# Cross-attention kernel: packing of the query operand, start-up of the value operand over four PSUM banks, and step order on the engines

A Trainium2 kernel in raw Bass, reviewed for correctness before it was run.

## The reference

~~~python
import numpy as np
import jax
import jax.numpy as jnp
def _softmax(x, axis=-1):
    return jax.nn.softmax(x, axis=axis)
def _gelu(x):
    return jax.nn.gelu(x, approximate=True)
def _silu(x):
    return jax.nn.silu(x)
def _sigmoid(x):
    return jax.nn.sigmoid(x)
def _layernorm(x, axis=-1, eps=1e-05):
    m = jnp.mean(x, axis=axis, keepdims=True)
    v = jnp.var(x, axis=axis, keepdims=True)
    return (x - m) / jnp.sqrt(v + eps)
def _scatter_add(tgt, idx, src, axis=0):
    return tgt.at[idx].add(src)
def _segment_sum(src, seg, n):
    return jax.ops.segment_sum(src, seg, n)
kernel_name = 'mk_xattn_seq_d1_seqx_r2_015b94'
def setup_inputs(seed: int=0):
    np.random.seed(seed)
    _w = jnp.asarray
    def _rec_inputs():
        import jax
        import jax.numpy as jnp
        _rk = jax.random.key(seed)
        x = -0.0001108 + 0.9999 * jax.random.normal(jax.random.fold_in(_rk, 1), (2, 2048, 640), jnp.float32)
        _lenS = 2048 - jax.random.randint(jax.random.fold_in(_rk, 7), (2,), 0, max(1, 2048 // 4) + 1, jnp.int32)
        _lenS2 = 77 - jax.random.randint(jax.random.fold_in(_rk, 8), (2,), 0, max(1, 77 // 4) + 1, jnp.int32)
        _ctx_2048P = jax.random.normal(jax.random.fold_in(_rk, 11), (2, 16, 1024), jnp.float32)
        _ctx_2048c = jax.random.dirichlet(jax.random.fold_in(_rk, 511), 0.3 * jnp.ones((16,), jnp.float32), (2, 77))
        _ctx_2048t = jnp.einsum('bsk,bkd->bsd', _ctx_2048c, _ctx_2048P)
        _ctx_2048t = _ctx_2048t * jax.lax.rsqrt(jnp.mean(jnp.square(_ctx_2048t)) + 1e-12) * 0.953939
        ctx_2048 = -0.000395056 + 1.00006 * (_ctx_2048t + 0.3 * jax.random.normal(jax.random.fold_in(_rk, 611), (2, 77, 1024), jnp.float32))
        return (x, ctx_2048)
    x, ctx_2048 = _rec_inputs()
    def _L0_xattn_setup():
        import jax, jax.numpy as jnp
        import numpy as np
        NUM_HEADS = 20
        TEXT_LEN = 77
        IP_SCALE = 1.0
        def _attend(q, k, v, sm_scale):
            scores = jnp.einsum('bhsd,bhld->bhsl', q, k) * sm_scale
            probs = jax.nn.softmax(scores, axis=-1)
            return jnp.einsum('bhsl,bhld->bhsd', probs, v)
        def _split_heads(x, h):
            b, s, c = x.shape
            return x.reshape(b, s, h, c // h).transpose(0, 2, 1, 3)
        def _merge_heads(x):
            b, h, s, d = x.shape
            return x.transpose(0, 2, 1, 3).reshape(b, s, h * d)
        key = jax.random.key(seed)
        ks = jax.random.split(key, 8)
        B, S, C, CC, L = (8, 2048, 640, 1024, TEXT_LEN + 4)
        sd_q = 1.0 / np.sqrt(C)
        sd_kv = 1.0 / np.sqrt(CC)
        return {'hidden_states': jax.random.normal(ks[0], (B, S, C), jnp.float32), 'encoder_hidden_states': jax.random.normal(ks[1], (B, L, CC), jnp.float32), 'Wq': jax.random.normal(ks[2], (C, C), jnp.float32) * sd_q, 'Wk': jax.random.normal(ks[3], (C, CC), jnp.float32) * sd_kv, 'Wv': jax.random.normal(ks[4], (C, CC), jnp.float32) * sd_kv, 'Wk_ip': jax.random.normal(ks[5], (C, CC), jnp.float32) * sd_kv, 'Wv_ip': jax.random.normal(ks[6], (C, CC), jnp.float32) * sd_kv, 'Wo': jax.random.normal(ks[7], (C, C), jnp.float32) * sd_q, 'bo': jnp.zeros((C,), jnp.float32)}
    _L0_xattn_all = _L0_xattn_setup()
    _L0_xattn_in = {k: v for k, v in _L0_xattn_all.items() if k in ('Wq', 'Wk', 'Wv', 'Wk_ip', 'Wv_ip', 'Wo', 'bo')}
    del _L0_xattn_all
    return {'x': x, 'ctx_2048': ctx_2048, 'L0_xattn_Wq': _L0_xattn_in['Wq'], 'L0_xattn_Wk': _L0_xattn_in['Wk'], 'L0_xattn_Wv': _L0_xattn_in['Wv'], 'L0_xattn_Wk_ip': _L0_xattn_in['Wk_ip'], 'L0_xattn_Wv_ip': _L0_xattn_in['Wv_ip'], 'L0_xattn_Wo': _L0_xattn_in['Wo'], 'L0_xattn_bo': _L0_xattn_in['bo']}
def reference(x, ctx_2048, L0_xattn_Wq, L0_xattn_Wk, L0_xattn_Wv, L0_xattn_Wk_ip, L0_xattn_Wv_ip, L0_xattn_Wo, L0_xattn_bo):
    import jax
    import jax.numpy as jnp
    def _L0_xattn_ref(hidden_states, encoder_hidden_states, Wq, Wk, Wv, Wk_ip, Wv_ip, Wo, bo):
        import jax, jax.numpy as jnp
        import numpy as np
        NUM_HEADS = 20
        TEXT_LEN = 77
        IP_SCALE = 1.0
        def _attend(q, k, v, sm_scale):
            scores = jnp.einsum('bhsd,bhld->bhsl', q, k) * sm_scale
            probs = jax.nn.softmax(scores, axis=-1)
            return jnp.einsum('bhsl,bhld->bhsd', probs, v)
        def _split_heads(x, h):
            b, s, c = x.shape
            return x.reshape(b, s, h, c // h).transpose(0, 2, 1, 3)
        def _merge_heads(x):
            b, h, s, d = x.shape
            return x.transpose(0, 2, 1, 3).reshape(b, s, h * d)
        residual = hidden_states
        B, S, C = hidden_states.shape
        H = NUM_HEADS
        D = C // H
        sm_scale = 1.0 / jnp.sqrt(jnp.asarray(D, hidden_states.dtype))
        text = encoder_hidden_states[:, :TEXT_LEN, :]
        ip = encoder_hidden_states[:, TEXT_LEN:, :]
        q = _split_heads(hidden_states @ Wq.T, H)
        k = _split_heads(text @ Wk.T, H)
        v = _split_heads(text @ Wv.T, H)
        out_text = _merge_heads(_attend(q, k, v, sm_scale))
        k_ip = _split_heads(ip @ Wk_ip.T, H)
        v_ip = _split_heads(ip @ Wv_ip.T, H)
        out_ip = _merge_heads(_attend(q, k_ip, v_ip, sm_scale))
        out = out_text + IP_SCALE * out_ip
        out = out @ Wo.T + bo
        return out + residual
    x = _L0_xattn_ref(x, ctx_2048, L0_xattn_Wq, L0_xattn_Wk, L0_xattn_Wv, L0_xattn_Wk_ip, L0_xattn_Wv_ip, L0_xattn_Wo, L0_xattn_bo)
    return x
_drawn_inputs = setup_inputs
def setup_inputs(seed=0):
    import zlib
    import numpy as np
    out = dict(_drawn_inputs(seed))
    spreads = {'L0_xattn_bo': (0.0, 0.1)}
    factors = {}
    for name, (base, spread) in spreads.items():
        noise = np.random.default_rng([zlib.crc32(name.encode()), seed]).standard_normal(out[name].shape)
        drawn = base * np.exp(spread * noise) if base else spread * noise
        out[name] = jnp.asarray(drawn.astype(out[name].dtype))
    for name, factor in factors.items():
        out[name] = (out[name] * factor).astype(out[name].dtype)
    return out
~~~

## The kernel before

This version failed with a data race:

~~~text
PsumBankConflict: PSUM bank conflict (core 0): DVE READ(ps_q) and the earlier Activation READ(ps_q) both use PSUM bank 0, partitions 0-31, and nothing orders them: the earlier instruction is Activation instruction #12 and engine DVE is only synchronized with Activation instructions through #11. Two engines may not access one 2048-byte PSUM bank within the same 32-partition quadrant at the same time, reads included and whether or not their bytes overlap (here partitions 0-31 on Activation and 0-127 on DVE): the bank is one single-ported RAM per partition and the hardware does not arbitrate. On trn2 the NEFF runs to completion and NRT reports TRAINIUM_NC_ERROR_TYPE_PSUM_COLLISION (NRT_EXEC_COMPLETED_WITH_ERR, code 1004), a colliding read can return corrupted data and a colliding Activation or DVE write is mostly dropped; measured for every pairing of a PE write, an Activation read or write and a DVE read or write in one block, clean across quadrants and across banks. Order the two with a semaphore wait, or put them on different banks. (neuron-cc's scheduler fences such pairs, in a pass concourse does not run; Tile serializes the accesses to each PSUM bank.)
Prior Instruction I-1271 : ACT TensorCopy out=[dt.float32r@q_packed_set:[[6144, 32], [1, 512]]] in=[dt.float32@ps_q_set:[[512, 32], [1, 512]]]  update:S[packhi_done]++1
[cut]
~~~

~~~python
import numpy as np
from contextlib import ExitStack
import concourse.bass as bass
from concourse import mybir
F32 = mybir.dt.float32
F32R = mybir.dt.float32r
F16 = mybir.dt.float16
ALU = mybir.AluOpType
ACT = mybir.ActivationFunctionType
AX_X = mybir.AxisListType.X
HEADS = 20
P = 128
TB = 512
MM32 = 3
def xattn_kernel(nc, x, ctx, wq, wk, wv, wo, bo, out):
    NB, _, G, _ = x.shape
    C = G * P
    HG = HEADS // G
    D = C // HEADS
    CC = ctx.shape[1]
    BL = ctx.shape[2]
    B = 2
    L = BL // B
    BPB = NB // B
    NU = NB * G
    TT = TB // P
    SCALE = float(D) ** -0.5
    TINY = 1e-30
    RS = 3
    KR = 3 * D + 1
    def split(u):
        return u // G, u % G
    def slot_uses(u):
        t, g = split(u)
        per_block = len([h for h in range(G) if h % RS == g % RS])
        return per_block * t + g // RS + 1
    def slot_before(u):
        g = u % G
        return next(v for v in range(u - 1, u - 2 * G, -1) if v % G % RS == g % RS)
    def out_tile(s):
        t, g = split(s)
        t, k = (t - 1, g - 1) if g >= 1 else (t - 2, G - 1)
        return (t, k) if 0 <= t < NB else None
    def x_split_at(s):
        t, g = split(s)
        return t + 1 if g == 3 and 0 <= t < NB - 1 else None
    def attn_split_at(s):
        t, g = split(s)
        return t - 1 if g == 0 and 1 <= t <= NB else None
    STEPS = range(-2, NU + G + 2)
    DVE_CHUNKS, POOL_CHUNKS = (1, 3), (0, 2, 4)
    DVE_HEADS, POOL_HEADS = (0,), (1, 2, 3)
    with ExitStack() as stack:
        def sb(name, shape, dt, into=stack):
            return into.enter_context(nc.sbuf_tensor(name, shape, dt))
        def sem(name):
            return stack.enter_context(nc.semaphore(name))
        wq_hi = sb("wq_hi", [P, G, C], F32R)
        wq_lo = sb("wq_lo", [P, G, C], F32R)
        wo_hi = sb("wo_hi", [P, G, C], F32R)
        wo_lo = sb("wo_lo", [P, G, C], F32R)
        k_packed = sb("k_packed", [P, G, HG, BL], F32R)
        k_diag = sb("k_diag", [P, G, B, HG * L], F32R)
        v_hi = sb("v_hi", [L, B, C], F16)
        v_lo = sb("v_lo", [L, B, C], F16)
        v_scale = sb("v_scale", [P, G], F32)
        v_inv = sb("v_inv", [P, G], F32)
        bias = sb("bias", [P, G], F32)
        ident = sb("ident", [P, P], F32)
        ones = sb("ones", [L, D], F16)
        x_f = sb("x_f", [P, G, TB], F32)
        x_hi = sb("x_hi", [P, G, TB], F32R)
        x_lo = sb("x_lo", [P, G, TB], F32R)
        q_hi = sb("q_hi", [P, RS, TB], F32R)
        q_lo = sb("q_lo", [P, RS, TB], F32R)
        q_packed = sb("q_packed", [P, RS, HG, TB], F32R)
        mx = sb("mx", [P, RS, HG, TT], F32)
        mxT = sb("mxT", [HG * TT, RS, P], F32R)
        early = ExitStack()
        stage_a = sb("stage_a", [P, CC, C], F32, early)
        stage_b = sb("stage_b", [P, CC, C], F32, early)
        ctx_sb = sb("ctx_sb", [P, CC, BL], F32, early)
        vT = sb("vT", [P, G, BL], F32, early)
        k_hi = sb("k_hi", [P, G, BL], F32R, early)
        k_lo = sb("k_lo", [P, G, BL], F32R, early)
        early.close()
        p_f = sb("p_f", [L, 2, TB], F32)
        p_hi = sb("p_hi", [L, HG, TB], F16)
        p_lo = sb("p_lo", [L, HG, TB], F16)
        rden = sb("rden", [P, TB], F32)
        attn = sb("attn", [P, G, TB], F32)
        attn_hi = sb("attn_hi", [P, G, TB], F32R)
        attn_lo = sb("attn_lo", [P, G, TB], F32R)
        x_res = sb("x_res", [P, RS, TB], F32)
        out_sb = sb("out_sb", [P, RS, TB], F32)
        def bank(name):
            return stack.enter_context(nc.psum_tensor(name, [P, 512], F32))
        ps_q, ps_o, ps_pv, ps_den = bank("ps_q"), bank("ps_o"), bank("ps_pv"), bank("ps_den")
        ps_s = [bank("ps_s0"), bank("ps_s1")]
        ps_m = [bank("ps_m0"), bank("ps_m1")]
        ps_mT = ps_m[0][0:HG * TT, 512 - P:512]
        wq_in, wk_in, wv_in, wo_in, ctx_in, bias_in = (sem(n) for n in (
            "wq_in", "wk_in", "wv_in", "wo_in", "ctx_in", "bias_in"))
        wq_hi_done, wq_lo_done, wo_hi_done, wo_lo_done = (sem(n) for n in (
            "wq_hi_done", "wq_lo_done", "wo_hi_done", "wo_lo_done"))
        zero_done, const_done, diag_done, kpack_in = (sem(n) for n in ("zero_done", "const_done", "diag_done", "kpack_in"))
        kproj_done, khi_done, klo_done = (sem(n) for n in ("kproj_done", "khi_done", "klo_done"))
        vproj_done, vmax_done, vinv_done, vT_done, vtr_done, vhi_done, vlo_done = (sem(n) for n in (
            "vproj_done", "vmax_done", "vinv_done", "vT_done", "vtr_done", "vhi_done", "vlo_done"))
        x_in, xhi_done, xlo_dve, xlo_pool = sem("x_in"), sem("xhi_done"), sem("xlo_dve"), sem("xlo_pool")
        q_done, qhi_done, qlo_done = sem("q_done"), sem("qhi_done"), sem("qlo_done")
        pack_in = [sem(f"pack_in{i}") for i in range(RS)]
        PACK = 16 * (2 * HG + 1)
        ms_done, max_done, mT_done, mT_copied = sem("ms_done"), sem("max_done"), sem("mT_done"), sem("mT_copied")
        s_done, pf_done, phi_done = sem("s_done"), sem("pf_done"), sem("phi_done")
        plo_dve, plo_pool = sem("plo_dve"), sem("plo_pool")
        packhi_done = sem("packhi_done")
        pv_done, rden_done, norm_done = sem("pv_done"), sem("rden_done"), sem("norm_done")
        ahi_done, alo_dve, alo_pool = sem("ahi_done"), sem("alo_dve"), sem("alo_pool")
        o_done, outs_done = sem("o_done"), sem("outs_done")
        res_in = [sem(f"res_in{i}") for i in range(RS)]
        out_in = [sem(f"out_in{i}") for i in range(RS)]
        block = stack.enter_context(nc.Block())
        @block.sync
        def _(sp):
            sp.dma_start(stage_a[:, 0:G, :], wq).then_inc(wq_in, 16)
            sp.dma_start(x_f[:, :, :], x[0]).then_inc(x_in, 16)
            sp.dma_start(ctx_sb[:, :, :], ctx).then_inc(ctx_in, 16)
            sp.dma_start(stage_b[:, :, :], wk).then_inc(wk_in, 16)
            sp.dma_start(bias[:, :], bo).then_inc(bias_in, 16)
            sp.wait_ge(wq_hi_done, G)
            sp.wait_ge(wq_lo_done, G)
            sp.dma_start(stage_a[:, :, :], wv).then_inc(wv_in, 16)
            sp.wait_ge(kproj_done, G)
            sp.dma_start(stage_b[:, 0:G, :], wo).then_inc(wo_in, 16)
            sp.wait_ge(khi_done, G)
            sp.wait_ge(klo_done, G)
            for i in range(HG):
                for row, src in ((0, k_hi), (D, k_hi), (2 * D, k_lo)):
                    sp.dma_start(k_packed[row:row + D, :, i, :].bitcast(F32),
                                 src[D * i:D * (i + 1), :, :].bitcast(F32)).then_inc(kpack_in, 16)
            def load_x(t):
                sp.wait_ge(xhi_done, G * t)
                sp.wait_ge(xlo_dve, len(DVE_CHUNKS) * t)
                sp.wait_ge(xlo_pool, len(POOL_CHUNKS) * t)
                sp.dma_start(x_f[:, :, :], x[t]).then_inc(x_in, 16)
            def load_max(u):
                t, g = split(u)
                sp.wait_ge(mT_copied, u + 1)
                if slot_before(u) >= 0:
                    sp.wait_ge(s_done, HG * (slot_before(u) + 1))
                sp.dma_start(q_packed[3 * D:KR, g % RS, :, :].bitcast(F32).rearrange("o i (a c) -> o (i a) c", c=P),
                             mxT[:, g % RS, :].bitcast(F32)).then_inc(pack_in[g % RS], 16)
            def pack_q(u):
                t, g = split(u)
                if slot_before(u) >= 0:
                    sp.wait_ge(s_done, HG * (slot_before(u) + 1))
                sp.wait_ge(qhi_done, u + 1)
                for row, src, done in ((2 * D, q_hi, None), (D, q_lo, qlo_done)):
                    if done is not None:
                        sp.wait_ge(done, u + 1)
                    for i in range(HG):
                        sp.dma_start(q_packed[row:row + D, g % RS, i, :].bitcast(F32),
                                     src[D * i:D * (i + 1), g % RS, :].bitcast(F32)).then_inc(pack_in[g % RS], 16)
            for s in STEPS:
                if 0 <= s + 1 < NU:
                    load_max(s + 1)
                if 0 <= s + 2 < NU:
                    pack_q(s + 2)
                if s % G == 3 and 0 <= s // G + 2 < NB:
                    load_x(s // G + 2)
        @block.gpsimd
        def _(pool):
            nc.gpsimd.memset(k_diag[:, :, :, :].bitcast(F32), 0.0).then_inc(const_done, 1)
            pool.wait_ge(const_done, 1)
            nc.gpsimd.memset(k_packed[3 * D:KR, :, :, :].bitcast(F32), -1.0).then_inc(const_done, 1)
            pool.wait_ge(const_done, 2)
            nc.gpsimd.memset(ones[:, :], 1.0).then_inc(const_done, 1)
            pool.wait_ge(const_done, 3)
            nc.gpsimd.memset(ident[:, :], 0.0).then_inc(zero_done, 1)
            pool.wait_ge(zero_done, 1)
            nc.gpsimd.affine_select(out=ident[:, :], in_=ident[:, :], compare_op=ALU.not_equal, fill=1.0,
                                    base=0, pattern=[[-1, P]], channel_multiplier=1).then_inc(const_done, 1)
            def x_low(t, chunks):
                for c in chunks:
                    pool.wait_ge(xhi_done, G * t + c + 1)
                    nc.gpsimd.tensor_tensor(x_lo[:, c, :], x_f[:, c, :], x_hi[:, c, :].bitcast(F32),
                                            ALU.subtract).then_inc(xlo_pool, 1)
            def p_low(u, i):
                pool.wait_ge(phi_done, HG * u + i + 1)
                pool.wait_ge(pf_done, HG * u + i + 1)
                if u >= 1:
                    pool.wait_ge(pv_done, u)
                nc.gpsimd.tensor_tensor(p_lo[:, i, :], p_f[:, i % 2, :], p_hi[:, i, :],
                                        ALU.subtract).then_inc(plo_pool, 1)
            x_low(0, POOL_CHUNKS)
            pool.wait_ge(wo_in, 16)
            for c in range(G):
                pool.wait_ge(wo_hi_done, c + 1)
                nc.gpsimd.tensor_tensor(wo_lo[:, c, :], stage_b[:, c, :], wo_hi[:, c, :].bitcast(F32),
                                        ALU.subtract).then_inc(wo_lo_done, 1)
            for s in STEPS:
                xt, at = x_split_at(s), attn_split_at(s)
                if xt is not None:
                    x_low(xt, POOL_CHUNKS[:2])
                if 0 <= s < NU:
                    p_low(s, 1)
                    p_low(s, 2)
                if xt is not None:
                    x_low(xt, POOL_CHUNKS[2:])
                if 0 <= s < NU:
                    p_low(s, 3)
                if at is not None:
                    for c in POOL_CHUNKS:
                        pool.wait_ge(ahi_done, G * at + c + 1)
                        nc.gpsimd.tensor_tensor(attn_lo[:, c, :], attn[:, c, :], attn_hi[:, c, :].bitcast(F32),
                                                ALU.subtract).then_inc(alo_pool, 1)
        @block.scalar
        def _(act):
            def x_high(t, chunks):
                act.wait_ge(x_in, 16 * (t + 1))
                if t >= 1:
                    act.wait_ge(q_done, G * t)
                for c in chunks:
                    nc.scalar.copy(x_hi[:, c, :], x_f[:, c, :]).then_inc(xhi_done, 1)
            act.wait_ge(wq_in, 16)
            for c in range(G):
                nc.scalar.copy(wq_hi[:, c, :], stage_a[:, c, :]).then_inc(wq_hi_done, 1)
            x_high(0, range(G))
            def q_high(u):
                t, g = split(u)
                act.wait_ge(q_done, u + 1)
                if slot_before(u) >= 0:
                    act.wait_ge(s_done, HG * (slot_before(u) + 1))
                nc.scalar.copy(q_hi[:, g % RS, :], ps_q[:, :]).then_inc(qhi_done, 1)
                for i in range(HG):
                    nc.scalar.copy(q_packed[0:D, g % RS, i, :],
                                   ps_q[D * i:D * (i + 1), :]).then_inc(packhi_done, 1)
            def start_k():
                for g in range(G):
                    act.wait_ge(kproj_done, g + 1)
                    nc.scalar.copy(k_hi[:, g, :], ps_s[g % 2][:, 0:BL]).then_inc(khi_done, 1)
                act.wait_ge(const_done, 1)
                act.wait_ge(khi_done, G)
                for i in range(HG):
                    for b in range(B):
                        rows = slice(D * i, D * (i + 1))
                        nc.scalar.copy(k_diag[rows, :, b, L * i:L * (i + 1)],
                                       k_hi[rows, :, L * b:L * (b + 1)].bitcast(F32)).then_inc(diag_done, 1)
            def start_v():
                for n in range(G * B):
                    act.wait_ge(vtr_done, n + 1)
                    g, b = n // B, n % B
                    nc.scalar.copy(v_hi[:, b, P * g:P * (g + 1)], ps_s[n % 2][0:L, 0:P]).then_inc(vhi_done, 1)
                act.wait_ge(wo_in, 16)
                for c in range(G):
                    nc.scalar.copy(wo_hi[:, c, :], stage_b[:, c, :]).then_inc(wo_hi_done, 1)
            def attn_high(t, chunks):
                for c in chunks:
                    act.wait_ge(norm_done, G * t + c + 1)
                    if t >= 1:
                        act.wait_ge(o_done, G * t)
                    nc.scalar.copy(attn_hi[:, c, :], attn[:, c, :]).then_inc(ahi_done, 1)
            def exponentials(u, i):
                n = HG * u + i
                act.wait_ge(s_done, n + 1)
                if n >= 2:
                    before = n - 2
                    if before % HG in DVE_HEADS:
                        act.wait_ge(plo_dve, before // HG + 1)
                    else:
                        act.wait_ge(plo_pool, len(POOL_HEADS) * (before // HG) + POOL_HEADS.index(before % HG) + 1)
                nc.scalar.activation(p_f[:, i % 2, :], ps_s[i % 2][0:L, :], ACT.Exp,
                                     scale=SCALE).then_inc(pf_done, 1)
                if u >= 1:
                    act.wait_ge(pv_done, u)
                nc.scalar.activation(p_hi[:, i, :], ps_s[i % 2][0:L, :], ACT.Exp,
                                     scale=SCALE).then_inc(phi_done, 1)
            for s in STEPS:
                if s == 0:
                    start_v()
                    act.wait_ge(wo_lo_done, G)
                    act.wait_ge(vlo_done, G * B)
                    act.wait_ge(kpack_in, 16 * 3 * HG)
                xt, at = x_split_at(s), attn_split_at(s)
                if xt is not None:
                    x_high(xt, range(0, 3))
                if 0 <= s < NU:
                    exponentials(s, 0)
                    exponentials(s, 1)
                if xt is not None:
                    x_high(xt, range(3, G))
                if out_tile(s - 1) is not None:
                    t, k = out_tile(s - 1)
                    act.wait_ge(outs_done, G * t + k + 1)
                    act.dma_start(out[t, k], out_sb[:, k % RS, :]).then_inc(out_in[k % RS], 16)
                if 0 <= s < NU:
                    exponentials(s, 2)
                if at is not None:
                    attn_high(at, (0, 1))
                if 0 <= s < NU:
                    exponentials(s, 3)
                if 0 <= s + 1 < NU:
                    g = (s + 1) % G
                    act.wait_ge(mT_done, s + 2)
                    if slot_before(s + 1) >= 0:
                        act.wait_ge(s_done, HG * (slot_before(s + 1) + 1))
                    nc.scalar.copy(mxT[:, g % RS, :], ps_mT).then_inc(mT_copied, 1)
                if at is not None:
                    attn_high(at, (2, 3))
                if out_tile(s + 1) is not None:
                    t, k = out_tile(s + 1)
                    n = G * t + k
                    if slot_before(n) >= 0:
                        act.wait_ge(outs_done, slot_before(n) + 1)
                    else:
                        act.wait_ge(phi_done, 1)
                    act.dma_start(x_res[:, k % RS, :], x[t, :, k, :]).then_inc(res_in[k % RS], 16)
                if 0 <= s + 2 < NU:
                    q_high(s + 2)
                if at is not None:
                    attn_high(at, (4,))
                if s == -2:
                    start_k()
            for i in range(RS):
                act.wait_ge(out_in[i], 16 * NB * len([k for k in range(G) if k % RS == i]))
        @block.vector
        def _(dve):
            dve.wait_ge(wq_in, 16)
            for c in range(G):
                dve.wait_ge(wq_hi_done, c + 1)
                nc.vector.tensor_tensor(wq_lo[:, c, :], stage_a[:, c, :], wq_hi[:, c, :].bitcast(F32),
                                        ALU.subtract).then_inc(wq_lo_done, 1)
            def q_low(u):
                t, g = split(u)
                dve.wait_ge(qhi_done, u + 1)
                nc.vector.tensor_tensor(q_lo[:, g % RS, :], ps_q[:, :], q_hi[:, g % RS, :].bitcast(F32),
                                        ALU.subtract).then_inc(qlo_done, 1)
            def start_k():
                for g in range(G):
                    dve.wait_ge(khi_done, g + 1)
                    nc.vector.tensor_tensor(k_lo[:, g, :], ps_s[g % 2][:, 0:BL], k_hi[:, g, :].bitcast(F32),
                                            ALU.subtract).then_inc(klo_done, 1)
            def start_v():
                for g in range(G):
                    dve.wait_ge(vproj_done, g + 1)
                    nc.vector.tensor_reduce(v_scale[:, g:g + 1], ps_s[g % 2][:, 0:BL], AX_X, ALU.max,
                                            apply_absolute_value=True).then_inc(vmax_done, 1)
                    dve.wait_ge(vmax_done, 3 * g + 1)
                    nc.vector.tensor_scalar(v_scale[:, g:g + 1], v_scale[:, g:g + 1], TINY, None,
                                            ALU.max).then_inc(vmax_done, 1)
                    dve.wait_ge(vmax_done, 3 * g + 2)
                    nc.vector.reciprocal(v_inv[:, g:g + 1], v_scale[:, g:g + 1]).then_inc(vmax_done, 1)
                    dve.wait_ge(vmax_done, 3 * g + 3)
                    nc.vector.tensor_scalar(vT[:, g, :], ps_s[g % 2][:, 0:BL], v_inv[:, g:g + 1], None,
                                            ALU.mult).then_inc(vT_done, 1)
                for n in range(G * B):
                    g, b = n // B, n % B
                    dve.wait_ge(vhi_done, n + 1)
                    nc.vector.tensor_tensor(v_lo[:, b, P * g:P * (g + 1)], ps_s[n % 2][0:L, 0:P],
                                            v_hi[:, b, P * g:P * (g + 1)], ALU.subtract).then_inc(vlo_done, 1)
                dve.wait_ge(bias_in, 16)
            def reduce_max(u, tt):
                g = u % G
                dve.wait_ge(ms_done, TT * u + tt + 1)
                if slot_before(u) >= 0:
                    dve.wait_ge(mT_done, slot_before(u) + 1)
                nc.vector.tensor_reduce(mx[:, g % RS, :, tt],
                                        ps_m[tt % 2][:, 0:HG * L].rearrange("p (h k) -> p h k", k=L),
                                        AX_X, ALU.max).then_inc(max_done, 1)
            def invert_den(u, half):
                cols = slice(TB // 2 * half, TB // 2 * (half + 1))
                nc.vector.reciprocal(rden[:, cols], ps_den[:, cols]).then_inc(rden_done, 1)
            def normalise(u):
                t, g = split(u)
                dve.wait_ge(rden_done, 2 * (u + 1))
                if t >= 1:
                    dve.wait_ge(ahi_done, G * t)
                    dve.wait_ge(alo_dve, len(DVE_CHUNKS) * t)
                    dve.wait_ge(alo_pool, len(POOL_CHUNKS) * t)
                nc.vector.scalar_tensor_tensor(attn[:, g, :], ps_pv[:, :], v_scale[:, g:g + 1], rden[:, :],
                                               ALU.mult, ALU.mult).then_inc(norm_done, 1)
            def p_low(u, i):
                dve.wait_ge(phi_done, HG * u + i + 1)
                dve.wait_ge(pf_done, HG * u + i + 1)
                nc.vector.tensor_tensor(p_lo[:, i, :], p_f[:, i % 2, :], p_hi[:, i, :],
                                        ALU.subtract).then_inc(plo_dve, 1)
            def x_low(t):
                for c in DVE_CHUNKS:
                    dve.wait_ge(xhi_done, G * t + c + 1)
                    nc.vector.tensor_tensor(x_lo[:, c, :], x_f[:, c, :], x_hi[:, c, :].bitcast(F32),
                                            ALU.subtract).then_inc(xlo_dve, 1)
            def attn_low(t, c):
                dve.wait_ge(ahi_done, G * t + c + 1)
                nc.vector.tensor_tensor(attn_lo[:, c, :], attn[:, c, :], attn_hi[:, c, :].bitcast(F32),
                                        ALU.subtract).then_inc(alo_dve, 1)
            def finish_out(t, k):
                n = G * t + k
                dve.wait_ge(o_done, n + 1)
                dve.wait_ge(res_in[k % RS], 16 * slot_uses(n))
                if slot_before(n) >= 0:
                    dve.wait_ge(out_in[k % RS], 16 * (slot_uses(n) - 1))
                nc.vector.scalar_tensor_tensor(out_sb[:, k % RS, :], ps_o[:, :], bias[:, k:k + 1],
                                               x_res[:, k % RS, :], ALU.add, ALU.add).then_inc(outs_done, 1)
            x_low(0)
            for s in STEPS:
                if s == 0:
                    start_v()
                xt, at = x_split_at(s), attn_split_at(s)
                if 0 <= s + 1 < NU:
                    reduce_max(s + 1, 0)
                    reduce_max(s + 1, 1)
                if 0 <= s - 1 < NU:
                    dve.wait_ge(pv_done, s)
                    invert_den(s - 1, 0)
                if xt is not None:
                    x_low(xt)
                if 0 <= s + 1 < NU:
                    reduce_max(s + 1, 2)
                    reduce_max(s + 1, 3)
                if 0 <= s < NU:
                    p_low(s, 0)
                if 0 <= s - 1 < NU:
                    invert_den(s - 1, 1)
                    normalise(s - 1)
                if out_tile(s) is not None:
                    finish_out(*out_tile(s))
                if at is not None:
                    attn_low(at, 1)
                if 0 <= s + 2 < NU:
                    q_low(s + 2)
                if at is not None:
                    attn_low(at, 3)
                if s == -2:
                    start_k()
        @block.tensor
        def _(pe):
            def project(ps, w_hi, w_lo, a_hi, a_lo, k, part, ready=None):
                for c in part:
                    if ready is not None:
                        ready(c)
                    for n, (w, a) in enumerate(((w_hi, a_hi), (w_lo, a_hi), (w_hi, a_lo))):
                        last = nc.tensor.matmul(ps[:, :], w[:, c, P * k:P * (k + 1)], a[:, c, :],
                                                start=(c == 0 and n == 0), stop=(c == G - 1 and n == MM32 - 1))
                return last
            def wait_chunk(hi, lo_dve, lo_pool, t, c):
                pe.wait_ge(hi, G * t + c + 1)
                if c in DVE_CHUNKS:
                    pe.wait_ge(lo_dve, len(DVE_CHUNKS) * t + DVE_CHUNKS.index(c) + 1)
                else:
                    pe.wait_ge(lo_pool, len(POOL_CHUNKS) * t + POOL_CHUNKS.index(c) + 1)
            def project_q(u):
                t, g = split(u)
                def ready(c):
                    if u == 0:
                        pe.wait_ge(wq_hi_done, c + 1)
                        pe.wait_ge(wq_lo_done, c + 1)
                    if g == 0:
                        wait_chunk(xhi_done, xlo_dve, xlo_pool, t, c)
                if u >= 1:
                    pe.wait_ge(packhi_done, HG * u)
                    pe.wait_ge(qlo_done, u)
                project(ps_q, wq_hi, wq_lo, x_hi, x_lo, g, range(G), ready).then_inc(q_done, 1)
            def project_ctx(w, ps, g):
                for c in range(CC):
                    last = nc.tensor.matmul(ps[:, 0:BL], w[:, c, P * g:P * (g + 1)], ctx_sb[:, c, :],
                                            start=(c == 0), stop=(c == CC - 1))
                return last
            def start_k():
                pe.wait_ge(wk_in, 16)
                pe.wait_ge(ctx_in, 16)
                for g in range(G):
                    if g >= 2:
                        pe.wait_ge(klo_done, g - 1)
                    project_ctx(stage_b, ps_s[g % 2], g).then_inc(kproj_done, 1)
            def start_v():
                pe.wait_ge(wv_in, 16)
                for g in range(G):
                    if g < 2:
                        pe.wait_ge(klo_done, G)
                    else:
                        pe.wait_ge(vT_done, g - 1)
                    project_ctx(stage_a, ps_s[g % 2], g).then_inc(vproj_done, 1)
                pe.wait_ge(const_done, 4)
                pe.wait_ge(vT_done, G)
                for n in range(G * B):
                    g, b = n // B, n % B
                    if n >= 2:
                        pe.wait_ge(vlo_done, n - 1)
                    nc.tensor.transpose(ps_s[n % 2][0:L, 0:P], vT[:, g, L * b:L * (b + 1)],
                                        ident[:, :]).then_inc(vtr_done, 1)
            def max_scores(u, tt):
                t, g = split(u)
                pe.wait_ge(qhi_done, u + 1)
                if tt >= 2:
                    pe.wait_ge(max_done, TT * u + tt - 1)
                elif u >= 1:
                    pe.wait_ge(max_done, TT * (u - 1) + tt + 3)
                    pe.wait_ge(mT_copied, u)
                nc.tensor.matmul(ps_m[tt % 2][:, 0:HG * L], q_hi[:, g % RS, P * tt:P * (tt + 1)],
                                 k_diag[:, g, t // BPB, :], start=True, stop=True).then_inc(ms_done, 1)
            def transpose_max(u):
                pe.wait_ge(max_done, TT * (u + 1))
                nc.tensor.transpose(ps_mT, mx[:, u % G % RS, :, :].rearrange("p i t -> p (i t)"),
                                    ident[:, :]).then_inc(mT_done, 1)
            def scores(u, i):
                t, g = split(u)
                b = t // BPB
                if i == 0:
                    pe.wait_ge(pack_in[g % RS], PACK * slot_uses(u))
                    pe.wait_ge(packhi_done, HG * (u + 1))
                if HG * u + i >= 2:
                    pe.wait_ge(phi_done, HG * u + i - 1)
                nc.tensor.matmul(ps_s[i % 2][0:L, :], k_packed[0:KR, g, i, L * b:L * (b + 1)],
                                 q_packed[0:KR, g % RS, i, :], start=True, stop=True).then_inc(s_done, 1)
            def values(u):
                t, g = split(u)
                b = t // BPB
                pe.wait_ge(phi_done, HG * (u + 1))
                pe.wait_ge(plo_dve, len(DVE_HEADS) * (u + 1))
                pe.wait_ge(plo_pool, len(POOL_HEADS) * (u + 1))
                if u >= 1:
                    pe.wait_ge(norm_done, u)
                for n, (v, p) in enumerate(((v_hi, p_hi), (v_lo, p_hi), (v_hi, p_lo))):
                    for i in range(HG):
                        nc.tensor.matmul(ps_pv[D * i:D * (i + 1), :], v[:, b, P * g + D * i:P * g + D * (i + 1)],
                                         p[:, i, :], start=(n == 0), stop=(n == 2), tile_position=(0, D * i))
                for n, p in enumerate((p_hi, p_lo)):
                    for i in range(HG):
                        last = nc.tensor.matmul(ps_den[D * i:D * (i + 1), :], ones[:, :], p[:, i, :],
                                                start=(n == 0), stop=(n == 1), tile_position=(0, D * i))
                last.then_inc(pv_done, 1)
            def project_out(t, k, part):
                n = G * t + k
                def ready(c):
                    if k == 0:
                        wait_chunk(ahi_done, alo_dve, alo_pool, t, c)
                if part[0] == 0 and n >= 1:
                    pe.wait_ge(outs_done, n)
                last = project(ps_o, wo_hi, wo_lo, attn_hi, attn_lo, k, part, ready)
                if part[-1] == G - 1:
                    last.then_inc(o_done, 1)
            for s in STEPS:
                if s == 0:
                    start_v()
                    pe.wait_ge(vlo_done, G * B)
                    pe.wait_ge(kpack_in, 16 * 3 * HG)
                if s == -1:
                    pe.wait_ge(diag_done, HG * B)
                if s == G + 1:
                    pe.wait_ge(wo_hi_done, G)
                    pe.wait_ge(wo_lo_done, G)
                max_unit = s + 1 if 0 <= s + 1 < NU else None
                tile = out_tile(s)
                if 0 <= s - 1 < NU:
                    values(s - 1)
                if max_unit is not None:
                    max_scores(max_unit, 0)
                    max_scores(max_unit, 1)
                if 0 <= s < NU:
                    scores(s, 0)
                    scores(s, 1)
                if tile is not None:
                    project_out(*tile, range(0, 3))
                if max_unit is not None:
                    max_scores(max_unit, 2)
                    max_scores(max_unit, 3)
                if 0 <= s < NU:
                    scores(s, 2)
                if tile is not None:
                    project_out(*tile, range(3, G))
                if 0 <= s < NU:
                    scores(s, 3)
                if max_unit is not None:
                    transpose_max(max_unit)
                if 0 <= s + 2 < NU:
                    project_q(s + 2)
                if s == -2:
                    start_k()
def kernel(x, ctx_2048, L0_xattn_Wq, L0_xattn_Wk, L0_xattn_Wv, L0_xattn_Wk_ip, L0_xattn_Wv_ip, L0_xattn_Wo,
           L0_xattn_bo):
    import concourse.bacc as bacc
    from concourse.bass_utils import run_bass_kernel_spmd
    Bn, S, C = x.shape
    _, L, CC = ctx_2048.shape
    G = C // P
    NB = Bn * S // TB
    def w_layout(w):
        w = np.asarray(w)
        return np.ascontiguousarray(w.reshape(w.shape[0], -1, P).transpose(2, 1, 0))
    arrays = {
        "x": np.ascontiguousarray(np.asarray(x).reshape(NB, TB, G, P).transpose(0, 3, 2, 1)),
        "ctx": w_layout(np.asarray(ctx_2048).reshape(Bn * L, CC)),
        "wq": w_layout(L0_xattn_Wq),
        "wk": w_layout(L0_xattn_Wk),
        "wv": w_layout(L0_xattn_Wv),
        "wo": w_layout(L0_xattn_Wo),
        "bo": np.ascontiguousarray(np.asarray(L0_xattn_bo).reshape(G, P).T),
    }
    nc = bacc.Bacc("TRN2", target_bir_lowering=False, num_devices=1)
    aps = [nc.dram_tensor(f"in_{n}", a.shape, mybir.dt.from_np(a.dtype), kind="ExternalInput").ap()
           for n, a in arrays.items()]
    out = nc.dram_tensor("out", (NB, G, P, TB), F32, kind="ExternalOutput").ap()
    xattn_kernel(nc, *aps, out)
    r = run_bass_kernel_spmd(nc, [{f"in_{n}": a for n, a in arrays.items()}], core_ids=[0])
    got = r.results[0]["out"]
    return got.transpose(0, 3, 1, 2).reshape(Bn, S, C)
~~~

## The change

The version removes the ACT/DVE overlap on the query PSUM bank by packing `q_packed` from the SBUF copy `q_hi`, so ACT reads `ps_q` only once per unit. It also pulls the value projection and transposes forward to the end of step -2. There they rotate over four banks (`ps_v`) and handle both batches in one copy and one subtract. In the steady loop, ACT splits the next `x` block later, between the exponentials, so that the first exponentials of a step start sooner.

~~~diff
--- before.py
+++ after.py
@@ -97,8 +97,9 @@
             return stack.enter_context(nc.psum_tensor(name, [P, 512], F32))
         ps_q, ps_o, ps_pv, ps_den = bank("ps_q"), bank("ps_o"), bank("ps_pv"), bank("ps_den")
         ps_s = [bank("ps_s0"), bank("ps_s1")]
         ps_m = [bank("ps_m0"), bank("ps_m1")]
+        ps_v = [ps_s[0], ps_s[1], ps_pv, ps_den]
         ps_mT = ps_m[0][0:HG * TT, 512 - P:512]
         wq_in, wk_in, wv_in, wo_in, ctx_in, bias_in = (sem(n) for n in (
             "wq_in", "wk_in", "wv_in", "wo_in", "ctx_in", "bias_in"))
         wq_hi_done, wq_lo_done, wo_hi_done, wo_lo_done = (sem(n) for n in (
@@ -232,11 +233,12 @@
                 act.wait_ge(q_done, u + 1)
                 if slot_before(u) >= 0:
                     act.wait_ge(s_done, HG * (slot_before(u) + 1))
                 nc.scalar.copy(q_hi[:, g % RS, :], ps_q[:, :]).then_inc(qhi_done, 1)
+                act.wait_ge(qhi_done, u + 1)
                 for i in range(HG):
                     nc.scalar.copy(q_packed[0:D, g % RS, i, :],
-                                   ps_q[D * i:D * (i + 1), :]).then_inc(packhi_done, 1)
+                                   q_hi[D * i:D * (i + 1), g % RS, :].bitcast(F32)).then_inc(packhi_done, 1)
             def start_k():
                 for g in range(G):
                     act.wait_ge(kproj_done, g + 1)
                     nc.scalar.copy(k_hi[:, g, :], ps_s[g % 2][:, 0:BL]).then_inc(khi_done, 1)
@@ -247,12 +249,13 @@
                         rows = slice(D * i, D * (i + 1))
                         nc.scalar.copy(k_diag[rows, :, b, L * i:L * (i + 1)],
                                        k_hi[rows, :, L * b:L * (b + 1)].bitcast(F32)).then_inc(diag_done, 1)
             def start_v():
-                for n in range(G * B):
-                    act.wait_ge(vtr_done, n + 1)
-                    g, b = n // B, n % B
-                    nc.scalar.copy(v_hi[:, b, P * g:P * (g + 1)], ps_s[n % 2][0:L, 0:P]).then_inc(vhi_done, 1)
+                for g in range(G):
+                    act.wait_ge(vtr_done, B * (g + 1))
+                    nc.scalar.copy(v_hi[:, :, P * g:P * (g + 1)],
+                                   ps_v[g % 4][0:L, 0:B * P].rearrange("l (b c) -> l b c", b=B)).then_inc(vhi_done, 1)
+            def split_wo():
                 act.wait_ge(wo_in, 16)
                 for c in range(G):
                     nc.scalar.copy(wo_hi[:, c, :], stage_b[:, c, :]).then_inc(wo_hi_done, 1)
             def attn_high(t, chunks):
@@ -277,26 +280,25 @@
                 nc.scalar.activation(p_hi[:, i, :], ps_s[i % 2][0:L, :], ACT.Exp,
                                      scale=SCALE).then_inc(phi_done, 1)
             for s in STEPS:
                 if s == 0:
-                    start_v()
                     act.wait_ge(wo_lo_done, G)
-                    act.wait_ge(vlo_done, G * B)
+                    act.wait_ge(vlo_done, G)
                     act.wait_ge(kpack_in, 16 * 3 * HG)
                 xt, at = x_split_at(s), attn_split_at(s)
-                if xt is not None:
-                    x_high(xt, range(0, 3))
                 if 0 <= s < NU:
                     exponentials(s, 0)
                     exponentials(s, 1)
                 if xt is not None:
-                    x_high(xt, range(3, G))
+                    x_high(xt, range(0, 3))
                 if out_tile(s - 1) is not None:
                     t, k = out_tile(s - 1)
                     act.wait_ge(outs_done, G * t + k + 1)
                     act.dma_start(out[t, k], out_sb[:, k % RS, :]).then_inc(out_in[k % RS], 16)
                 if 0 <= s < NU:
                     exponentials(s, 2)
+                if xt is not None:
+                    x_high(xt, range(3, G))
                 if at is not None:
                     attn_high(at, (0, 1))
                 if 0 <= s < NU:
                     exponentials(s, 3)
@@ -321,8 +323,10 @@
                 if at is not None:
                     attn_high(at, (4,))
                 if s == -2:
                     start_k()
+                    start_v()
+                    split_wo()
             for i in range(RS):
                 act.wait_ge(out_in[i], 16 * NB * len([k for k in range(G) if k % RS == i]))
         @block.vector
         def _(dve):
@@ -343,23 +347,23 @@
                                             ALU.subtract).then_inc(klo_done, 1)
             def start_v():
                 for g in range(G):
                     dve.wait_ge(vproj_done, g + 1)
-                    nc.vector.tensor_reduce(v_scale[:, g:g + 1], ps_s[g % 2][:, 0:BL], AX_X, ALU.max,
+                    nc.vector.tensor_reduce(v_scale[:, g:g + 1], ps_v[(g + 2) % 4][:, 0:BL], AX_X, ALU.max,
                                             apply_absolute_value=True).then_inc(vmax_done, 1)
                     dve.wait_ge(vmax_done, 3 * g + 1)
                     nc.vector.tensor_scalar(v_scale[:, g:g + 1], v_scale[:, g:g + 1], TINY, None,
                                             ALU.max).then_inc(vmax_done, 1)
                     dve.wait_ge(vmax_done, 3 * g + 2)
                     nc.vector.reciprocal(v_inv[:, g:g + 1], v_scale[:, g:g + 1]).then_inc(vmax_done, 1)
                     dve.wait_ge(vmax_done, 3 * g + 3)
-                    nc.vector.tensor_scalar(vT[:, g, :], ps_s[g % 2][:, 0:BL], v_inv[:, g:g + 1], None,
+                    nc.vector.tensor_scalar(vT[:, g, :], ps_v[(g + 2) % 4][:, 0:BL], v_inv[:, g:g + 1], None,
                                             ALU.mult).then_inc(vT_done, 1)
-                for n in range(G * B):
-                    g, b = n // B, n % B
-                    dve.wait_ge(vhi_done, n + 1)
-                    nc.vector.tensor_tensor(v_lo[:, b, P * g:P * (g + 1)], ps_s[n % 2][0:L, 0:P],
-                                            v_hi[:, b, P * g:P * (g + 1)], ALU.subtract).then_inc(vlo_done, 1)
+                for g in range(G):
+                    dve.wait_ge(vhi_done, g + 1)
+                    nc.vector.tensor_tensor(v_lo[:, :, P * g:P * (g + 1)],
+                                            ps_v[g % 4][0:L, 0:B * P].rearrange("l (b c) -> l b c", b=B),
+                                            v_hi[:, :, P * g:P * (g + 1)], ALU.subtract).then_inc(vlo_done, 1)
                 dve.wait_ge(bias_in, 16)
             def reduce_max(u, tt):
                 g = u % G
                 dve.wait_ge(ms_done, TT * u + tt + 1)
@@ -403,10 +407,8 @@
                 nc.vector.scalar_tensor_tensor(out_sb[:, k % RS, :], ps_o[:, :], bias[:, k:k + 1],
                                                x_res[:, k % RS, :], ALU.add, ALU.add).then_inc(outs_done, 1)
             x_low(0)
             for s in STEPS:
-                if s == 0:
-                    start_v()
                 xt, at = x_split_at(s), attn_split_at(s)
                 if 0 <= s + 1 < NU:
                     reduce_max(s + 1, 0)
                     reduce_max(s + 1, 1)
@@ -432,8 +434,9 @@
                 if at is not None:
                     attn_low(at, 3)
                 if s == -2:
                     start_k()
+                    start_v()
         @block.tensor
         def _(pe):
             def project(ps, w_hi, w_lo, a_hi, a_lo, k, part, ready=None):
                 for c in part:
@@ -457,9 +460,8 @@
                         pe.wait_ge(wq_lo_done, c + 1)
                     if g == 0:
                         wait_chunk(xhi_done, xlo_dve, xlo_pool, t, c)
                 if u >= 1:
-                    pe.wait_ge(packhi_done, HG * u)
                     pe.wait_ge(qlo_done, u)
                 project(ps_q, wq_hi, wq_lo, x_hi, x_lo, g, range(G), ready).then_inc(q_done, 1)
             def project_ctx(w, ps, g):
                 for c in range(CC):
@@ -475,21 +477,21 @@
                     project_ctx(stage_b, ps_s[g % 2], g).then_inc(kproj_done, 1)
             def start_v():
                 pe.wait_ge(wv_in, 16)
                 for g in range(G):
-                    if g < 2:
-                        pe.wait_ge(klo_done, G)
+                    if g < 4:
+                        pe.wait_ge(klo_done, min(G, 4 + g))
                     else:
-                        pe.wait_ge(vT_done, g - 1)
-                    project_ctx(stage_a, ps_s[g % 2], g).then_inc(vproj_done, 1)
+                        pe.wait_ge(vT_done, g - 3)
+                    project_ctx(stage_a, ps_v[(g + 2) % 4], g).then_inc(vproj_done, 1)
                 pe.wait_ge(const_done, 4)
                 pe.wait_ge(vT_done, G)
-                for n in range(G * B):
-                    g, b = n // B, n % B
-                    if n >= 2:
-                        pe.wait_ge(vlo_done, n - 1)
-                    nc.tensor.transpose(ps_s[n % 2][0:L, 0:P], vT[:, g, L * b:L * (b + 1)],
-                                        ident[:, :]).then_inc(vtr_done, 1)
+                for g in range(G):
+                    if g >= 4:
+                        pe.wait_ge(vlo_done, g - 3)
+                    for b in range(B):
+                        nc.tensor.transpose(ps_v[g % 4][0:L, P * b:P * (b + 1)], vT[:, g, L * b:L * (b + 1)],
+                                            ident[:, :]).then_inc(vtr_done, 1)
             def max_scores(u, tt):
                 t, g = split(u)
                 pe.wait_ge(qhi_done, u + 1)
                 if tt >= 2:
@@ -541,10 +543,9 @@
                 if part[-1] == G - 1:
                     last.then_inc(o_done, 1)
             for s in STEPS:
                 if s == 0:
-                    start_v()
-                    pe.wait_ge(vlo_done, G * B)
+                    pe.wait_ge(vlo_done, G)
                     pe.wait_ge(kpack_in, 16 * 3 * HG)
                 if s == -1:
                     pe.wait_ge(diag_done, HG * B)
                 if s == G + 1:
@@ -576,8 +577,9 @@
                 if 0 <= s + 2 < NU:
                     project_q(s + 2)
                 if s == -2:
                     start_k()
+                    start_v()
 def kernel(x, ctx_2048, L0_xattn_Wq, L0_xattn_Wk, L0_xattn_Wv, L0_xattn_Wk_ip, L0_xattn_Wv_ip, L0_xattn_Wo,
            L0_xattn_bo):
     import concourse.bacc as bacc
     from concourse.bass_utils import run_bass_kernel_spmd
~~~

## The check

The check is the build for the chip, then a run in the instruction-level simulator with its race detector on. The run must end, and the outputs must be finite and agree with the reference within bounds. The ways it can end:

A. it passes
B. a data race: two accesses to the same memory (SBUF, PSUM or DRAM) that nothing orders, a PSUM bank conflict among them
C. a semaphore race: a wait that different increments can meet, or an increment or clear that is not ordered with a wait and can change what the wait sees
D. deadlock or hang: instructions wait on each other for ever, whether the build finds the cycle, the simulator stops, or the run times out
E. NaN or inf turns up in an output or on the way
F. wrong values: finite, but they differ from the reference by more than the check allows
G. a read of memory that was never written or still holds another tile's data, or an access out of bounds
H. the build refuses the kernel: no space, an operand or instruction that the hardware rules do not allow, or a check of the builder such as low-precision accumulation
I. the chip stops the program with an error

## The review, before the run

Sizes: NB=8, G=5, HG=4, D=32, L=77, NU=40, RS=3, and steps run from -2 to 46.

**Query bank `ps_q`.** ACT reads it once and increments `qhi_done`. DVE `q_low` waits `qhi_done >= u+1`, and PE waits `qlo_done >= u` before rewriting. The old conflict is gone, and dropping the PE wait on `packhi_done` is sound. The new copies read `q_hi` after `act.wait_ge(qhi_done, u + 1)`. PE `scores` still waits `packhi_done >= HG*(u+1)`. A `q_hi` slot is rewritten only after `s_done` of the unit that held it before.

**Value start-up.** Projections use ps_pv, ps_den, ps_s0, ps_s1, ps_pv.
- For g=2 and g=3, `klo_done` 5 covers the last K reads of ps_s0 and ps_s1.
- For g=4, `vT_done` 1 covers the first ps_pv read.
- Transposes wait `vT_done` 5. The fifth reuses ps_s0 after `vlo_done` 1.
- ACT waits `vtr_done` 2(g+1), and DVE reads after `vhi_done` g+1, so no two engines share a bank.
- Two transposes fill columns 0-255 of one bank. A later start clears written-bits, not data.
- `scores` and `values` come after PE's `vlo_done` 5.
- `const_done` 4 now precedes the first `transpose_max`, which reads `ident`.

**Aliased early buffers.** p_f, p_hi, p_lo, rden and attn lie over stage_a and stage_b. ACT at s=0 waits `wo_lo_done` 5, `vlo_done` 5 and `kpack_in` 192, and later writers inherit that order through `phi_done` and `pv_done`.

**Semaphore counts.** `pack_in` gets 9 DMAs, 144 per slot use, and a new use starts only after the old scores. `vmax_done` counts 3 per g. `kpack_in` counts 12×16. All match their waits.

**Shapes and numerics.** The `[77, 2, 128]` views agree on both sides. The hi/lo arithmetic is unchanged.

**ACT order in the x-split step.** This is the place that deserves the least trust. First case: s=3, xt=1. ACT now runs exponentials 0 and 1, then `x_high(xt, range(0, 3))`, exponential 2, and only then `x_high(xt, range(3, G))`.
- After the first part `xhi_done` is 5+3=8.
- Exponential (3,2) has n=14, so `before`=12. Head 12%4=0 is in `DVE_HEADS`, so ACT executes `act.wait_ge(plo_dve, before // HG + 1)`, which needs 4. DVE has given 3, for units 0 to 2.
- The fourth comes from DVE `p_low(3, 0)`. DVE's order in that step is reduce_max 0 and 1, `invert_den(s - 1, 0)`, `x_low(xt)`, reduce_max 2 and 3, then `p_low(s, 0)`. This order was not changed.
- `x_low(1)` handles chunks (1, 3). Chunk 1 needs `xhi_done` 7 and passes. Chunk 3 needs G*1+3+1=9.
- The ninth increment is in the second part of `x_high`, behind exponential (3,2).

ACT waits for DVE's `p_low(3, 0)`, and DVE waits for ACT's chunk 3. Neither count can come from another engine: only ACT increments `xhi_done`, and only DVE's `p_low` increments `plo_dve`. In the old order both `x_high` parts preceded exponential 2, so the cycle did not exist.

The others then stall. PE stops in `transpose_max(4)` with `max_done` 18 of 20. Pool stops in `p_low(3, 2)` on `phi_done` 15. SP stops on `mT_copied` 5.

Steps -2 to 2 have no x split and show no earlier unordered pair. The remaining doubt is whether a race in that stretch is reported first. `x_res`, `out_sb` and `attn_hi` are first touched at step 5 or later, so they cannot fail first.

Chances: A 2%, B 3%, C 1%, D 91%, E 0.5%, F 1%, G 0.5%, H 1%, I 0%.

Forecast: D.

## The result

The version deadlocked.

~~~text
DeadlockException: Deadlock detected!
simulate(): machine quiescent with 10 timeline(s) still parked — deadlock:
  core 0 I-1425: parked on SemWait { wait: SyncWait { sync_type: semaphore, id: 141, ant_name: Some("plo_dve"), wait_mode: sem_ge_imm, wait_value: Some(4), wait_reg: None }, receive_overhead_ns: 8 }
  core 0 I-1427: parked on DeviceAcquire { device: Engine { engine: Activation, component: WAIT_STAGE }, role: OTHER, parts: DeviceParts { mask: 65535, mode: 0 } }
  core 0 I-1429: parked on DeviceAcquire { device: Engine { engine: Activation, component: WAIT_STAGE }, role: OTHER, parts: DeviceParts { mask: 65535, mode: 0 } }
  core 0 I-142: parked on SemWait { wait: SyncWait { sync_type: semaphore, id: 137, ant_name: Some("mT_copied"), wait_mode: sem_ge_imm, wait_value: Some(5), wait_reg: None }, receive_overhead_ns: 0 }
  core 0 I-3031: parked on SemWait { wait: SyncWait { sync_type: semaphore, id: 125, ant_name: Some("xhi_done"), wait_mode: sem_ge_imm, wait_value: Some(9), wait_reg: None }, receive_overhead_ns: 7 }
  core 0 I-3033: parked on DeviceAcquire { device: Engine { engine: DVE, component: WAIT_STAGE }, role: OTHER, parts: DeviceParts { mask: 65535, mode: 0 } }
  core 0 I-4537: parked on DeviceAcquire { device: Engine { engine: PE, component: WAIT_STAGE }, role: OTHER, parts: DeviceParts { mask: 65535, mode: 0 } }
  core 0 I-4537: parked on SemWait { wait: SyncWait { sync_type: semaphore, id: 135, ant_name: Some("max_done"), wait_mode: sem_ge_imm, wait_value: Some(20), wait_reg: None }, receive_overhead_ns: 29 }
  core 0 I-4540: parked on DeviceAcquire { device: Engine { engine: PE, component: WAIT_STAGE }, role: OTHER, parts: DeviceParts { mask: 65535, mode: 0 } }
  core 0 I-731: parked on SemWait { wait: SyncWait { sync_type: semaphore, id: 140, ant_name: Some("phi_done"), wait_mode: sem_ge_imm, wait_value: Some(15), wait_reg: None }, receive_overhead_ns: 8 }
  Core 0: ACT waits for DVE, DVE waits for ACT.
  Core 0: ACT is stuck at I-1425 (Activation, kernel.py:276): plo_dve (Sem141) is 3 and must be >= 4. DVE I-3040 (TensorTensor, kernel.py:390) would add 1, but comes 6 instructions after I-3031, where DVE is stuck; 36 more instructions would add to it.
  Core 0: DVE is stuck at I-3031 (TensorTensor, kernel.py:395): xhi_done (Sem125) is 8 and must be >= 9. ACT I-1430 (TensorCopy, kernel.py:226) would add 1, but comes 3 instructions after I-1425, where ACT is stuck; 31 more instructions would add to it.
[cut]
~~~

## The repair

A later version passed the same check. Against the failing version:

~~~diff
--- before.py
+++ after.py
@@ -415,13 +415,13 @@
                 if 0 <= s - 1 < NU:
                     dve.wait_ge(pv_done, s)
                     invert_den(s - 1, 0)
-                if xt is not None:
-                    x_low(xt)
                 if 0 <= s + 1 < NU:
                     reduce_max(s + 1, 2)
                     reduce_max(s + 1, 3)
                 if 0 <= s < NU:
                     p_low(s, 0)
+                if xt is not None:
+                    x_low(xt)
                 if 0 <= s - 1 < NU:
                     invert_den(s - 1, 1)
                     normalise(s - 1)
~~~

## Which parts matter

Each of these was run through the same check:

- only the part of the repair at lines 418 to 419 (from `if xt is not None:`) of the failing version: deadlocked, as before
- only the part of the repair at lines 425 to 425 (from `if 0 <= s - 1 < NU:`) of the failing version: deadlocked, as before

## Why

**The fault.** In the steps that split a new `x` block, ACT and DVE each wait for an increment that stands later in the other's program. ACT's second `x_high` call was moved behind an exponential that depends on DVE. DVE's order, which depends on that call, was left as it was.

The first such step is s=3, where `x_split_at` gives xt=1. The two code orders are:

- ACT: exponentials (3,0) and (3,1), `x_high(xt, range(0, 3))`, exponential (3,2), `x_high(xt, range(3, G))`.
- DVE: `reduce_max` 0 and 1, `invert_den(s - 1, 0)`, `x_low(xt)`, `reduce_max` 2 and 3, `p_low(s, 0)`.

On ACT, the waiting exponential stands before the copy that DVE needs. On DVE, the waiting subtract in `x_low` stands before the `p_low` that ACT needs.

**The counts.**

- Exponential (3,2) has n=14 and `before`=12, a DVE head. It needs `plo_dve` 12//4+1 = 4. Units 0 to 2 have given 3.
- The fourth increment is DVE's `p_low(3, 0)`, which stands after `x_low(1)`.
- `x_low(1)` handles chunks 1 and 3. Chunk 3 needs `xhi_done` 5+3+1 = 9.
- Block 0 gave 5 and the first `x_high` part gave 3, so the count is 8. The ninth comes from the second part, behind exponential (3,2).

The tool prints these values: `plo_dve (Sem141) is 3 and must be >= 4` and `xhi_done (Sem125) is 8 and must be >= 9`.

The other parked waits follow from the cycle:

- PE's `transpose_max(4)` needs `max_done` 20. DVE has done 16 + 2, because `reduce_max` 2 and 3 stand after `x_low`.
- Pool's `p_low(3, 2)` needs `phi_done` 15.
- SP's `load_max(4)` needs `mT_copied` 5.

Before the change both `x_high` parts preceded exponential (3,2), so this cycle was absent.

**The repair.** It moves DVE's `x_low(xt)` behind `p_low(s, 0)`. `p_low(3, 0)` needs `phi_done` 13 and `pf_done` 13, both from exponential (3,0), which ACT has already run. The fourth `plo_dve` then arrives, exponential (3,2) runs, and the second `x_high` part brings `xhi_done` to 9, which `x_low(1)` needs for chunk 3, and then to 10. This cures the ordering. No wait is weakened and no count changes.

**The parts.** Each part of the repair alone deadlocked, so this repair needs both.

- With only the insertion, the early `x_low(xt)` is still there and closes the same cycle.
- With only the deletion, `x_low` runs on DVE for block 0 alone and `xlo_dve` stays at 2. PE's `project_q(5)` needs 3 for chunk 1, and SP's `load_x(2)` needs 4. This is reasoned from the code.

The messages of those two runs are not printed, so which wait stopped each is not settled. Moving ACT's second `x_high` call back before exponential 2 should also break the cycle; not run.

**Not involved.** The packing from `q_hi`, the dropped `packhi_done` wait, the `ps_v` rotation and the earlier value start-up are untouched by the repair. The repaired version passed with them in place.

## On a chip

It would hang on a chip too, because the cycle consists of semaphore waits that no instruction able to run can satisfy. The Trainium skill's PSUM page calls the ScalarE and VectorE queues strict FIFO, so neither engine can run ahead to its later increment. Its page "Debugging Trainium Hangs" lists an unsatisfiable set of semaphore waits among the causes of a hang; no chip run is shown.

## The review in hindsight

The review was right in letter and cause. The deciding step was to list ACT's new order and DVE's unchanged order for s=3 side by side and put numbers on both waits: "Exponential (3,2) has n=14, so `before`=12", needing `plo_dve` 4 with 3 given, against chunk 3 needing `xhi_done` 9 with 8 given.

It then checked that no other engine increments either semaphore, which turned a suspicious order into a proven cycle. The predicted stalls, on `max_done` 20, `phi_done` 15 and `mT_copied` 5, agree with the tool's parked waits; the predicted count of 18 for `max_done` is not in the printed part of the message.

Its remaining doubt was that a race in the first steps might be reported earlier. The run reached step 3 and stopped on the cycle, and the repaired version passed with the same start-up, so that doubt is closed.

## What to carry to other kernels

When a producer is moved later in one engine's program, list everything that now stands before it, and for each wait among those find the increment on the other engine and what stands before that. Two engines deadlock when each one's wait precedes the increment the other needs, even though every total count balances. Work out the first trip in which the moved code is active: here the five steps from -2 to 2, which have no `x` split, raised no error, and the next, s=3, stopped. A reordering across engines may need its partner move on the other engine.
